# A change to a kernel

A Trainium2 kernel in raw Bass. Each change is traced through the code before it is run; then its result is given, and at the end why.

## The inputs

From the reference program:

~~~python
kernel_name = 'mk_seq_postln_d1_jaxref_r8_fe7d10'
~~~

The reference program's inputs, by name, type and shape:

~~~text
L0_attn_x: float32 [2, 1024, 128]
L0_attn_W_in: float32 [128, 512]
L0_attn_conv_w: float32 [256, 1, 4]
L0_attn_conv_b: float32 [256]
L0_attn_W_x: float32 [256, 32]
L0_attn_W_dt: float32 [256, 256]
L0_attn_b_dt: float32 [256]
L0_attn_A_log: float32 [16]
L0_attn_D: float32 [256]
L0_attn_W_out: float32 [256, 128]
L0_ffn_w_g: float32 [128, 8]
L0_ffn_c_fc: float32 [8, 128, 512]
L0_ffn_c_proj: float32 [8, 512, 128]
~~~

## The kernel

This version passes the check below. Parts that the changes do not touch are left out, as marked.

~~~python
from contextlib import ExitStack
import numpy as np
import concourse.bass as bass
from concourse import mybir
from concourse.alu_op_type import AluOpType as ALU
F32 = mybir.dt.float32
BF16 = mybir.dt.bfloat16
U32 = mybir.dt.uint32
ACT = mybir.ActivationFunctionType
AX = mybir.AxisListType
P = 128
BATCH, SEQ, D_MODEL = 2, 1024, 128
D_INNER, D_STATE, D_CONV = 256, 16, 4
TOKENS = BATCH * SEQ
DT = D_INNER // P
CH = 512
NCH = SEQ // CH
NQ = TOKENS // CH
TILES = TOKENS // P
TPC = CH // P
PAD = D_CONV - 1
N_EXP, TOP_K, D_HID = 8, 2, 512
HT = D_HID // P
NEG_INF = -1000000000.0
CAPACITY = int(TOP_K * 1.25 * TOKENS / N_EXP)
CAPACITY += CAPACITY % 2
SLOT_TILES = CAPACITY // P
assert SLOT_TILES * P == CAPACITY
SLOTS = N_EXP * CAPACITY
ROW = D_MODEL + 2
ROW_TO, ROW_WEIGHT = D_MODEL, D_MODEL + 1
RESULTS = TOP_K * TOKENS
NOWHERE = 4 * RESULTS
CLEARS = 8
PAIRS = N_EXP // 2
HALF = CAPACITY // 2
ROW_SETS = 4
RUNS = TOP_K * TILES
EPS = 1e-05
GROUPS = NQ
WIDE = D_MODEL + N_EXP
LAST = NQ * D_STATE - 1
RING = 3
PRODUCTS = 4
C_SLOTS, C_PAIR = 4, 2
class Tally:
    def __init__(self):
        self.n = 0
    def up(self, k=1):
        self.n += k
        return self.n
def layer_program(nc, x, W_in, channel_values, conv_rows, W_x, W_dt, A_log, W_out, w_g, c_fc, c_proj, out):
    with ExitStack() as ctx:
        def sb(name, shape, dt=F32):
            return ctx.enter_context(nc.sbuf_tensor(name, shape, dt))
        def sem(name):
# ... lines 57 to 62 stand in the diff
        w_conv = sb("w_conv", [P, D_CONV, D_INNER])
        channel_sb = sb("channel_sb", [P, DT, D_CONV + 3])
        conv_w_sb = channel_sb[:, :, 0:D_CONV]
# ... lines 66 to 72 left out
        w_out_sb = sb("w_out_sb", [P, DT, D_MODEL])
# ... lines 74 to 76 left out
        w_g_sb = sb("w_g_sb", [P, N_EXP])
# ... lines 78 to 85 left out
        KEEP_AT, OFFSET_AT = N_EXP, N_EXP + TOP_K * N_EXP * (1 + TPC)
        route_values = sb("route_values", [P, OFFSET_AT + TOP_K * TPC])
        def route_parts(values):
            return (values[:, 0:N_EXP], values[:, KEEP_AT:OFFSET_AT],
                    values[:, OFFSET_AT:OFFSET_AT + TOP_K * TPC].rearrange("p (k j) -> p k j", k=TOP_K))
        blank = sb("blank", [P, SLOTS // P // CLEARS, ROW])
        zeros = sb("zeros", [P, RESULTS // P // CLEARS * D_MODEL])
        x_tok = sb("x_tok", [P, TILES, D_MODEL])
        x_chan = sb("x_chan", [P, BATCH, PAD + SEQ])
        x_in = sb("x_in", [P, DT, PAD + NCH * CH])
        z_tok = sb("z_tok", [P, TILES - TPC, D_INNER])
# ... lines 97 to 102 left out
        bc_parts = sb("bc_parts", [P, TOKENS], BF16)
# ... lines 104 to 109 left out
        product = sb("product", [P, PRODUCTS, DT, CH])
        c_wide = sb("c_wide", [P, C_SLOTS * C_PAIR, CH])
        carry = sb("carry", [P, D_STATE, DT])
        sent = sb("sent", [P, TOP_K, TILES, ROW])
        x1 = sent[:, 0, :, 0:D_MODEL]
        final = x_tok
        squares = sb("squares", [P, TPC, D_MODEL])
        sum_squares = sb("sum_squares", [P, TILES])
        epsilon = sb("epsilon", [P, 1])
        half_var = sb("half_var", [P, TILES])
        log_var1 = sb("log_var1", [P, TILES])
        rstd1 = sb("rstd1", [P, TILES])
        newton1 = sb("newton1", [P, TPC])
        logits = sb("logits", [P, TILES, N_EXP])
        sorted_logits = sb("sorted_logits", [P, TILES, N_EXP])
        sorted_experts = sb("sorted_experts", [P, TILES, N_EXP], U32)
        marks = sb("marks", [P, TOP_K + 1, N_EXP, 1 + TPC], BF16)
        marks_sum = sb("marks_sum", [P, TOP_K, N_EXP, 1 + TPC], BF16)
# ... lines 128 to 133 left out
        weight = sb("weight", [P, TOP_K, TPC])
        ranks = sb("ranks", [P, TOP_K + 1, N_EXP, TPC])
        rank = sb("rank", [P, TOP_K + 1, TPC])
# ... lines 137 to 152 stand in the diff
        rows_in = c_wide[:, :, :].rearrange("p k t -> p (k t)")[:, 0:ROW_SETS * SLOT_TILES * ROW].rearrange(
            "p (e s d) -> p e s d", e=ROW_SETS, d=ROW)
# ... lines 155 to 160 stand in the diff
        def y_part(j, d):
            at = j % 2 * D_INNER + d * P
            return psum[:, Y_BANK + j // 2, at:at + P]
        def out_tile(q, j):
            return psum[:, W_BANKS[j // 2], (j % 2) * WIDE:(j % 2 + 1) * WIDE]
        RANKS_AT, RANKS = 2 * WIDE, (TOP_K + 1) * N_EXP * TPC
        def ranks_psum(q):
            at = psum[:, W_BANKS[JOB[f"rank{q}"][0]], RANKS_AT:RANKS_AT + RANKS]
            return at.rearrange("p (k e j) -> p k e j", k=TOP_K + 1, e=N_EXP)
# ... lines 170 to 172 left out
        def x_of(q, k=PAD):
            b, c = divmod(q, NCH)
# ... lines 175 to 187 left out
        in_projected = [sem(f"in_projected{q}") for q in range(NCH)]
        z_projected = [sem(f"z_projected{q}") for q in range(NCH)]
# ... lines 190 to 217 left out
        dve_step = sem("dve_step")
        act_step = sem("act_step")
# ... lines 220 to 235 left out
        x1_ready = sem("x1_ready")
# ... lines 237 to 243 left out
        exps_ready = sem("exps_ready")
        slots_ready = sem("slots_ready")
        blanks_made = sem("blanks_made")
# ... lines 247 to 255 stand in the diff
        proj_loaded = [sem(f"proj_loaded{i}") for i in range(2)]
        rows_loaded = [sem(f"rows_loaded{i}") for i in range(ROW_SETS)]
        rows_turned = sem("rows_turned")
        rows_chan_ready = sem("rows_chan_ready")
        fc_done = sem("fc_done")
        hidden_ready = sem("hidden_ready")
        proj_done = sem("proj_done")
        rows_out_ready = sem("rows_out_ready")
        tags_copied = sem("tags_copied")
        result_tagged = sem("result_tagged")
# ... lines 266 to 279 stand in the diff
                ("bc3", 1), ("dt3a", 0), ("dt3b", 1), ("y1a", 0), ("y1b", 1), ("out1a", 0), ("out1b", 1), ("rank1", 1),
                ("y2a", 0), ("y2b", 1), ("out2a", 0), ("out2b", 1), ("rank2", 1),
                ("out3a", 0), ("out3b", 1), ("rank3", 2)]
        JOB = {name: (bank, sum(b == bank for _, b in JOBS[:k])) for k, (name, bank) in enumerate(JOBS)}
# ... lines 284 to 300 left out
        def _(sp):
            for q in range(NQ):
                sp.dma_start(x_tok[:, TPC * q:TPC * (q + 1), :], x_rows[:, TPC * q:TPC * (q + 1), :]).then_inc(x_loaded[q], 16)
                if q == 0:
                    sp.dma_start(w_in_sb[:, :], W_in).then_inc(w_in_loaded, 16)
            sp.dma_start(w_out_sb[:, :, :], W_out.rearrange("(t p) m -> p t m", p=P)).then_inc(w_late_loaded, 16)
            sp.dma_start(w_g_sb[:, :], w_g).then_inc(w_late_loaded, 16)
            blank_slots = slot_rows.rearrange("(g p r) d -> g p (r d)", g=CLEARS, p=P)
            blank_results = result_rows.rearrange("(g p r) d -> g p (r d)", g=CLEARS, p=P)
            def clear(g):
                sp.dma_start(blank_slots[g], blank[:, :, :].rearrange("p r d -> p (r d)")).then_inc(rows_cleared, 16)
                sp.dma_start(blank_results[g], zeros[:, :]).then_inc(rows_cleared, 16)
            def load_first(g, i):
                sp.dma_start(fc_sb[:, i, :], c_fc[bass.ds(2 * g + i, 1), :, :].rearrange("e p m -> p (e m)")).then_inc(fc_loaded[i], 16)
            def load_second(g, i):
                sp.dma_start(proj_sb[:, i, :, :],
                             c_proj[bass.ds(2 * g + i, 1), :, :].rearrange("e (h p) m -> p (e h) m", p=P)).then_inc(proj_loaded[i], 16)
            def load_rows(e):
                sp.dma_start(rows_in[:, e % ROW_SETS, :, :],
                             slot_rows[e * CAPACITY:(e + 1) * CAPACITY, :].rearrange("(s p) d -> p s d", p=P)).then_inc(rows_loaded[e % ROW_SETS], 16)
            def store_c(q):
                sp.wait_ge(bc_rows_ready, q + 1)
                sp.dma_start(c_rows[q], bc_sb[D_STATE:2 * D_STATE, :]).then_inc(c_stored, 16)
            def load_c(m):
                q, k = divmod(m, D_STATE // C_PAIR)
                i = m % C_SLOTS
                sp.wait_ge(c_stored, 16 * (q + 1))
                if m >= C_SLOTS:
                    sp.wait_ge(product_ready, C_PAIR * (m - C_SLOTS + 1))
                sp.dma_start(c_wide[:, i * C_PAIR:(i + 1) * C_PAIR, :].rearrange("p n t -> p (n t)"),
                             c_rows[q, k * C_PAIR:(k + 1) * C_PAIR, :].rearrange("n t -> (n t)").partition_broadcast(P)
                             ).then_inc(c_loaded[i], 16)
            def place_parts(q):
                at = slice(q * CH, (q + 1) * CH)
                sp.wait_ge(bc_split, 2 * q)
                sp.dma_start(bc_parts[64:96, at], bc_middle[64:96, :]).then_inc(bc_taken, 16)
                sp.dma_start(bc_parts[96:, at], bc_low[96:, :]).then_inc(bc_taken, 16)
            store_c(0)
            for m in range(NQ * D_STATE // C_PAIR):
# ... lines 340 to 342 left out
                if m % (D_STATE // C_PAIR) == 6 and m // (D_STATE // C_PAIR) < NQ - 1:
                    place_parts(m // (D_STATE // C_PAIR) + 1)
                if m == C_SLOTS - 1:
# ... lines 346 to 351 stand in the diff
            sp.wait_ge(seconds_sent, 16 * TILES)
            sp.wait_ge(firsts_sent, 16 * TILES)
            for e in range(ROW_SETS):
                load_rows(e)
            for e in range(2, N_EXP):
                sp.wait_ge(fc_done, HT * (e - 1))
                load_first(e // 2, e % 2)
                if e + 2 < N_EXP:
                    sp.wait_ge(rows_turned, e - 1)
                    sp.wait_ge(tags_copied, e - 1)
# ... lines 362 to 379 stand in the diff
        def _(pe):
            pe.wait_ge(ident_made, 2)
            def turn_x(q):
# ... lines 383 to 385 left out
                for j in range(TPC):
                    last = nc.tensor.transpose(psum[:, W_BANKS[q % 2], j * P:(j + 1) * P], x_tok[:, TPC * q + j, :], ident[:, :])
                last.then_inc(x_turned, 1)
# ... lines 389 to 394 left out
            def project_z(q, half, bank):
                if q == NQ - 1:
                    return nc.tensor.matmul(psum[:, bank, :], w_in_sb[:, (DT + half) * P:(DT + half + 1) * P], x_of(q), start=True, stop=True)
                b, c = divmod(q, NCH)
                for j in range(2):
                    t = PAD + c * CH + (2 * half + j) * P
                    last = nc.tensor.matmul(psum[:, bank, j * D_INNER:(j + 1) * D_INNER], x_chan[:, b, t:t + P], w_in_sb[:, D_INNER:],
                                            start=True, stop=True)
                return last
            def project_bc(q, bank):
                pe.wait_ge(u_ready, DT * (q + 1))
                for k in range(DT):
                    last = nc.tensor.matmul(psum[:, bank, :], w_x4[:, k, :, :].rearrange("p a b -> p (a b)"),
                                            u[:, k, q * CH:(q + 1) * CH], start=(k == 0), stop=(k == DT - 1))
                return last
            def project_dt(q, r, bank):
                for k in range(DT):
                    last = nc.tensor.matmul(psum[:, bank, :], w_dt_sb[:, k, r * P:(r + 1) * P],
                                            u[:, k, q * CH:(q + 1) * CH], start=(k == 0), stop=(k == DT - 1))
                return last
# ... lines 415 to 461 left out
            def add_to_y(U):
# ... lines 463 to 472 left out
                for j in range(TPC):
                    for d in range(DT):
                        last = nc.tensor.matmul(y_part(j, d), product[:, i, d, j * P:(j + 1) * P], ident[:, :], is_transpose=True,
# ... lines 476 to 488 left out
            def conv_job(q, d, taps):
                bank, made = job_bank(f"conv{q}{'ab'[d]}")
                for k in taps:
                    last = nc.tensor.matmul(psum[:, bank, :], w_conv[:, k, d * P:(d + 1) * P], x_of(q, k),
# ... lines 493 to 498 left out
            def turn_y(q):
                pe.wait_ge(gated, 2 * (q + 1))
                for d in range(DT):
                    bank, made = job_bank(f"y{q}{'ab'[d]}")
                    for j in range(TPC):
                        last = nc.tensor.transpose(psum[:, bank, j * P:(j + 1) * P], z_tok[:, TPC * q + j, d * P:(d + 1) * P], ident[:, :])
                    last.then_inc(made, 1)
            def project_out(q, pair):
                if q == NQ - 1:
                    pe.wait_ge(gated, 2 * q + pair + 1)
                    rows = z_last
                else:
# ... lines 511 to 513 left out
                    rows = y_chan
                bank, made = job_bank(f"out{q}{'ab'[pair]}")
                b, c = divmod(q, NCH)
                for j in range(2 * pair, 2 * pair + 2):
# ... lines 518 to 520 left out
                    last = nc.tensor.matmul(out_tile(q, j), x_chan[:, b, t:t + P], center[:, :], start=False, stop=True)
                last.then_inc(made, 1)
            def count_choices(q):
                bank, made = job_bank(f"rank{q}")
                pe.wait_ge(chosen_ready, q + 1)
                at = ranks_psum(q)
# ... lines 527 to 535 left out
            for k in range(DT):
                last = nc.tensor.matmul(psum[:, W_BANKS[1], k * WIDE:(k + 1) * WIDE], w_out_t[:, k, :], center[:, :], start=True, stop=True)
# ... lines 538 to 593 left out
            def turn_rows(g, i):
                e = 2 * g + i
                pe.wait_ge(rows_loaded[e % ROW_SETS], 16 * (e // ROW_SETS + 1))
                if not (isinstance(e, int) and e == 0):
                    pe.wait_ge(rows_chan_ready, e)
                for s in range(SLOT_TILES):
                    last = nc.tensor.transpose(psum[:, s // TPC, (s % TPC) * P:(s % TPC + 1) * P], rows_in[:, e % ROW_SETS, s, 0:D_MODEL], ident[:, :])
                last.then_inc(rows_turned, 1)
            def first_layer(g, i):
                e = 2 * g + i
                first = isinstance(e, int) and e == 0
                pe.wait_ge(fc_loaded[i], 16 * (g + 1))
                pe.wait_ge(rows_chan_ready, e + 1)
                for h in range(HT):
                    if not (first and h < 2):
                        pe.wait_ge(hidden_ready, HT * e + h - 1)
                    for s in range(2):
# ... lines 611 to 636 stand in the diff
            for _ in range(30):
                nc.tensor.transpose(psum[:, 2, 0:P], ident[:, :], ident[:, :])
            turn_rows(0, 0)
            first_layer(0, 0)
            turn_rows(0, 1)
# ... lines 642 to 657 stand in the diff
            act.dma_start(channel_sb[:, :, :], channel_values).then_inc(vectors_loaded, 16)
            act.dma_start(a_log_sb[:, :], A_log.partition_broadcast(P)).then_inc(vectors_loaded, 16)
            act.dma_start(w_x_sb[:, :, :], W_x.rearrange("(t p) m -> p t m", p=P)).then_inc(w_mid_loaded, 16)
# ... lines 661 to 665 left out
            nc.scalar.activation(selector[:, :, :], pick[:, 0:D_STATE].unsqueeze(2).to_broadcast([P, D_STATE, P]),
# ... lines 667 to 714 left out
            def decays(U):
                q, n = divmod(U, D_STATE)
                for d in range(DT):
# ... lines 718 to 721 left out
                    nc.scalar.activation(psum[:, A_BANK + d, :], dt[:, q % 2, d, :], ACT.Exp,
                                         scale=a_neg[:, n:n + 1]).then_inc(decay_ready, 1)
# ... lines 724 to 732 left out
            def take_bc(q):
                rows, taken = job_made(f"bc{q}")
# ... lines 735 to 739 left out
            def take_dt_job(q, d):
                rows, taken = job_made(f"dt{q}{'ab'[d]}")
# ... lines 742 to 755 left out
            def take_conv(q, d):
                rows, taken = job_made(f"conv{q}{'ab'[d]}")
                nc.scalar.activation(u[:, d, q * CH:(q + 1) * CH], rows, ACT.Identity, bias=conv_b_sb[:, d:d + 1]).then_inc(taken, 1)
            def take_z(q, half):
                rows, taken = job_made(f"z{q}{'ab'[half]}")
# ... lines 761 to 775 left out
            def copy_y(q):
                for d in range(DT):
                    rows, taken = job_made(f"y{q}{'ab'[d]}")
                    nc.scalar.activation(y_chan[:, d, :], rows, ACT.Copy).then_inc(taken, 1)
            def take_out(q, pair):
                act.wait_ge(logits_copied, 2 * q + pair + 1)
                rows, taken = job_made(f"out{q}{'ab'[pair]}")
                tiles = slice(TPC * q + 2 * pair, TPC * q + 2 * pair + 2)
# ... lines 784 to 787 left out
            def square(q):
                for j in range(TPC):
# ... lines 790 to 794 left out
                    nc.scalar.activation(squares[:, j, :], residual(q, j), ACT.Square, scale=D_MODEL ** -0.5,
                                         accum_out=sum_squares[:, t:t + 1]).then_inc(squared, 1)
            def guess_root(q):
                tiles = slice(TPC * q, TPC * (q + 1))
# ... lines 799 to 810 left out
            def copy_sent(q):
                act.wait_ge(x1_ready, TPC * (q + 1))
                tiles = slice(TPC * q, TPC * (q + 1))
# ... lines 814 to 873 left out
            def activate_hidden(g, i):
                e = 2 * g + i
                first = isinstance(g, int) and g == 0
                if not first:
                    act.wait_ge(proj_done, e - 1)
                for h in range(HT):
                    act.wait_ge(fc_done, HT * e + h + 1)
                    nc.scalar.activation(hidden[i][:, h, :].rearrange("p (s k) -> p s k", s=2),
                                         psum[:, 2 + 2 * (h % 2):4 + 2 * (h % 2), 0:HALF], ACT.Gelu).then_inc(hidden_ready, 1)
            for i in range(2):
                activate_hidden(0, i)
# ... lines 885 to 907 stand in the diff
            nc.gpsimd.memset(ident[:, :], 0.0).then_inc(ident_made, 1)
            gp.wait_ge(ident_made, 1)
# ... lines 910 to 912 left out
            for base in (0, 64, 96):
                gp.wait_ge(gp_step, step.up())
                nc.gpsimd.affine_select(out=pick[:, :], in_=pick[:, :], compare_op=ALU.not_equal, fill=1.0, base=-base,
                                        pattern=[[-1, 2 * D_STATE]], channel_multiplier=1).then_inc(pick_made if base == 96 else gp_step, 1)
            gp.wait_ge(w_mid_loaded, 32)
            nc.gpsimd.tensor_copy(w_x4[:, :, :, :], w_x_sb[:, :, :].unsqueeze(2).to_broadcast([P, DT, 4, 2 * D_STATE])).then_inc(w_x4_ready, 1)
            gp.wait_ge(vectors_loaded, 16 * 2)
            for d in range(DT):
                nc.gpsimd.tensor_tensor(diag_d[:, d, :], ident[:, :], d_sb[:, d:d + 1].to_broadcast([P, P]), ALU.mult).then_inc(diag_ready, 1)
            nc.gpsimd.tensor_scalar(center[:, 0:D_MODEL], ident[:, :], 1.0, -1.0 / D_MODEL, ALU.mult, ALU.add).then_inc(center_made, 1)
            gp.wait_ge(conv_rows_loaded, 16)
            gp.wait_ge(w_in_loaded, 16)
            nc.gpsimd.tensor_tensor(w_conv[:, :, :], conv_rows_sb[:, :, :],
                                    w_in_sb[:, 0:D_INNER].unsqueeze(1).to_broadcast([P, D_CONV, D_INNER]), ALU.mult).then_inc(w_conv_made, 1)
            nc.gpsimd.memset(blank[:, :, :], 0.0).then_inc(gp_step, 1)
            gp.wait_ge(gp_step, step.up())
            nc.gpsimd.memset(blank[:, :, ROW_TO:ROW_TO + 1], float(NOWHERE)).then_inc(blanks_made, 1)
            nc.gpsimd.memset(zeros[:, :], 0.0).then_inc(blanks_made, 1)
            nc.gpsimd.memset(upto[:, :], 1.0).then_inc(gp_step, 1)
            nc.gpsimd.memset(minus_upto[:, :], -1.0).then_inc(gp_step, 1)
            gp.wait_ge(gp_step, step.up(2))
            for rows in (upto, minus_upto):
                nc.gpsimd.affine_select(out=rows[:, :], in_=rows[:, :], compare_op=ALU.is_ge, fill=0.0, base=0,
# ... lines 936 to 939 left out
            nc.gpsimd.iota(numbers, pattern=[[1, N_EXP]], base=0, channel_multiplier=0,
                           allow_small_or_imprecise_dtypes=True).then_inc(consts_made, 1)
            for k, offset in enumerate((-1, CAPACITY)):
                nc.gpsimd.memset(offsets[:, k, :], float(4 * SLOTS + offset)).then_inc(consts_made, 1)
# ... lines 944 to 959 left out
            def split_bc(q):
                at = slice(q * CH, (q + 1) * CH)
# ... lines 962 to 979 left out
            def chain(ins):
                ins.then_inc(gp_step, 1)
                gp.wait_ge(gp_step, step.up())
            def score(q):
                tiles = slice(TPC * q, TPC * (q + 1))
# ... lines 985 to 1009 left out
            def scatter(k, j):
# ... lines 1011 to 1014 left out
                if k == 0:
                    gp.wait_ge(x1_ready, TPC * (q + 1))
                    if q:
                        gp.wait_ge(seconds_sent, 16 * TPC * q)
                else:
                    gp.wait_ge(sent_copied, q + 1)
                gp.indirect_dma_start(out=slot_rows, out_offset=bass.IndirectOffsetOnAxis(ap=scatter_at[:, k, j:j + 1], axis=0),
                                      in_=sent[:, k, j, :], in_offset=None, bounds_check=SLOTS - 1,
                                      oob_is_err=False).then_inc(seconds_sent if k else firsts_sent, 16)
            def scatter_some(q, first, count):
                for i in range(first, first + count):
                    scatter(i // TPC, TPC * q + i % TPC)
            for U in range(LAST + 1):
# ... lines 1028 to 1036 left out
                if q:
# ... lines 1038 to 1043 left out
                    if q == 1 and n == PLACE[q]:
                        gp.wait_ge(rows_cleared, 16 * 2 * CLEARS)
                        gp.wait_ge(sent_tagged, 1)
# ... lines 1047 to 1049 left out
                        scatter_some(q - 2, n + 1, 1)
            scatter_some(NQ - 2, 2, RUNS // NQ - 2)
            score(NQ - 1)
# ... lines 1053 to 1074 stand in the diff
            nc.vector.memset(x_in[:, :, 0:PAD], 0.0).then_inc(pads_made, 1)
            nc.vector.memset(x_chan[:, :, 0:PAD], 0.0).then_inc(pads_made, 1)
            def chain(ins):
                ins.then_inc(dve_step, 1)
                dve.wait_ge(dve_step, step.up())
# ... lines 1080 to 1082 left out
            def convolve(q):
                for d in range(DT):
                    dve.wait_ge(x_in_ready, DT * q + d + 1)
                    nc.vector.tensor_scalar(u[:, d, q * CH:(q + 1) * CH], x_in[:, d, q * CH:(q + 1) * CH],
                                            conv_w_sb[:, d, 0:1], conv_b_sb[:, d:d + 1], ALU.mult, ALU.add).then_inc(dve_step, 1)
                for k in range(1, D_CONV):
                    first = step.up(DT) - DT
                    for d in range(DT):
                        dve.wait_ge(dve_step, first + d + 1)
                        part = u[:, d, q * CH:(q + 1) * CH]
                        nc.vector.scalar_tensor_tensor(part, x_in[:, d, q * CH + k:(q + 1) * CH + k], conv_w_sb[:, d, k:k + 1], part,
                                                       ALU.mult, ALU.add).then_inc(conv_done if k == PAD else dve_step, 1)
            def split_bc():
                at = slice(0, CH)
                dve.wait_ge(first_parts_ready, 1)
                dve.wait_ge(bc_rows_ready, 1)
                chain(nc.vector.tensor_tensor(bc_rest[64:, :], bc_sb[64:, :], bc_parts[64:, at], ALU.subtract))
                chain(nc.vector.tensor_copy(bc_parts[64:, at], bc_rest[64:, :]))
                nc.vector.tensor_tensor(bc_parts[96:, at], bc_rest[96:, :], bc_parts[96:, at], ALU.subtract).then_inc(first_bc_taken, 1)
# ... lines 1102 to 1143 left out
            def sort(q):
                for pair in range(2):
                    bank, before = JOB[f"out{q}{'ab'[pair]}"]
                    dve.wait_ge(w_made[bank], before + 1)
                    tiles = slice(TPC * q + 2 * pair, TPC * q + 2 * pair + 2)
# ... lines 1149 to 1153 left out
                first = step.up(TPC) - TPC
                for j in range(TPC):
                    at = TPC * q + j
# ... lines 1157 to 1162 left out
            def mark(q):
                tiles = slice(TPC * q, TPC * (q + 1))
# ... lines 1165 to 1198 left out
            def rank_of(q):
                if q == NQ - 1:
                    return rank[:, :, :]
                at = OFFSET_AT + TOP_K * TPC
                return route_psum(q)[:, at:at + (TOP_K + 1) * TPC].rearrange("p (k j) -> p k j", j=TPC)
            def kept_of(q):
                if q == NQ - 1:
                    return kept[:, :, :]
                at = OFFSET_AT + (2 * TOP_K + 1) * TPC
# ... lines 1208 to 1211 left out
            def place(q):
                tiles = slice(TPC * q, TPC * (q + 1))
# ... lines 1214 to 1220 left out
            def place_weights(q):
                bank, _ = JOB[f"rank{q}"]
                tiles = slice(TPC * q, TPC * (q + 1))
                dve.wait_ge(weight_ready, q + 1)
                nc.vector.tensor_tensor(sent[:, :, tiles, ROW_WEIGHT], weight[:, :, :], kept_of(q), ALU.mult).then_inc(w_taken[bank], 1)
            for d in range(DT):
                dve.wait_ge(soft_ready, d + 1)
                dve.wait_ge(act_step, 4 + 3 * d)
                nc.vector.tensor_tensor(dt[:, 0, d, :], dt[:, 0, d, :], soft[:, d, :], ALU.add).then_inc(dt_ready, 1)
                dve.wait_ge(dt_ready, d + 1)
                nc.vector.tensor_tensor(dtu[:, 0, d, :], dt[:, 0, d, :], u[:, d, 0:CH], ALU.mult).then_inc(dtu_ready, 1)
# ... lines 1232 to 1253 left out
            dve.wait_ge(c_loaded[U // C_PAIR % C_SLOTS], 16 * (U // C_PAIR // C_SLOTS + 1))
            dve.wait_ge(scanned, DT * (U + 1))
            dve.wait_ge(summed, DT * (U - PRODUCTS + 1))
            nc.vector.tensor_tensor(product[:, U % PRODUCTS, d, :], state[:, U % RING, d, :], c_wide[:, U % (C_SLOTS * C_PAIR), :],
                                    ALU.mult).then_inc(last_product_ready, 1)
            for half in range(2):
                gate_last(half)
            sort(NQ - 1)
            mark(NQ - 1)
            take_ranks(NQ - 1)
# ... lines 1264 to 1288 stand in the diff
                nc.vector.tensor_scalar(tags[:, bass.ds(e, 1), :, :].rearrange("p a s k -> p (a s) k"),
                                        rows_in[:, e % ROW_SETS, :, ROW_TO:ROW], 1.0, None, ALU.mult).then_inc(tags_copied, 1)
                if not (isinstance(g, int) and g == 0):
                    dve.wait_ge(fc_done, HT * (e - 1))
                nc.vector.tensor_copy(rows_chan[:, i, :], psum[:, 0:2, :].rearrange("p b c -> p (b c)")[:, 0:CAPACITY]).then_inc(rows_chan_ready, 1)
            def copy_results(g, i):
                e = 2 * g + i
                if not (isinstance(g, int) and g == 0):
# ... lines 1297 to 1309 stand in the diff
                nc.vector.tensor_tensor(rows_out[:, i, :, :],
                                        psum[:, 6:8, :].rearrange("p b (j d) -> p (b j) d", d=D_MODEL)[:, 0:SLOT_TILES, :],
# ... lines 1312 to 1342 stand in the diff
    from concourse.bass_utils import run_bass_kernel_spmd
    columns = [np.asarray(a).reshape(D_INNER, -1) for a in (L0_attn_conv_w, L0_attn_conv_b, L0_attn_b_dt, L0_attn_D)]
    channel_values = np.concatenate(columns, axis=1).reshape(DT, P, D_CONV + 3).transpose(1, 0, 2)
# ... lines 1346 to 1350 left out
    args = [nc.dram_tensor(name, a.shape, mybir.dt.from_np(a.dtype), kind="ExternalInput").ap() for name, a in arrays.items()]
    args.append(nc.dram_tensor("out", (BATCH, SEQ, D_MODEL), F32, kind="ExternalOutput").ap())
    layer_program(nc, *args)
    result = run_bass_kernel_spmd(nc, [arrays], core_ids=[0])
    return result.results[0]["out"]
~~~

## The check

Each version is built for the chip and then run in the instruction-level simulator with its race detector on. The run must end, and the outputs must be finite and agree with the reference within bounds. A version can fail by a data race, a semaphore race, a deadlock, NaN or inf, wrong values, a read of memory that it has not written, or a refusal by the build. The simulator fills memory that was never written with NaN and refuses most reads of bytes that still belong to an earlier tile. The race detector takes semaphore waits and drains, with what follows from them, as order. Queue order serves between TensorE's matmuls and transposes, except in the row-tile case below; on another engine it does not order a compute instruction's write after an earlier compute instruction's read, whatever the distance. It also counts as data races, when nothing orders them, two engines on one PSUM bank and 32-partition quadrant, reads included; two matmuls from different row tiles of one tiling mode into one bank and quadrant; and two Pool instructions in which different Q7 cores both read or both write the same 16 partitions, the cores being counted from each operand's start partition. A wait on an engine's compute instruction covers its earlier compute instructions. Most reads of SBUF or PSUM bytes last written under another tensor's name are refused, padding included.

## Change 1, to the kernel above

~~~diff
--- before.py
+++ after.py
@@ -57,6 +57,7 @@
             return ctx.enter_context(nc.semaphore(name))
         slot_rows = nc.dram_tensor("slot_rows", [SLOTS, ROW], F32, kind="Internal").ap()
         result_rows = nc.dram_tensor("result_rows", [RESULTS, D_MODEL], F32, kind="Internal").ap()
+        last_rows = nc.dram_tensor("last_rows", [TOKENS, D_MODEL], F32, kind="Internal").ap()
         c_rows = nc.dram_tensor("c_rows", [NQ, D_STATE, CH], F32, kind="Internal").ap()
         w_in_sb = sb("w_in_sb", [P, 2 * D_INNER])
         conv_rows_sb = sb("conv_rows_sb", [P, D_CONV, D_INNER])
@@ -137,16 +138,18 @@
         kept = sb("kept", [P, TOP_K, TPC])
         slot_base = sb("slot_base", [P, TOP_K, TPC])
         scatter_at = sb("scatter_at", [P, TOP_K, TILES], U32)
-        stats = sb("stats", [P, TILES, 6])
-        moments = sb("moments", [P, TILES, 2])
+        late_squares = sb("late_squares", [P, TPC // 2, D_MODEL])
+        sum_squares2 = sb("sum_squares2", [P, TILES])
+        half_var2 = sb("half_var2", [P, TILES])
         log_var = sb("log_var", [P, TILES])
         rstd = sb("rstd", [P, TILES])
         newton = sb("newton", [P, TILES])
-        shift = sb("shift", [P, TILES])
         fc_sb = sb("fc_sb", [P, 2, D_HID])
         proj_sb = sb("proj_sb", [P, 2, HT, D_MODEL])
+        proj_sums = sb("proj_sums", [P, N_EXP, HT])
         tags = sb("tags", [P, N_EXP, SLOT_TILES, 2])
         result_at = sb("result_at", [P, 2, SLOT_TILES], U32)
+        behind = sb("behind", [P, SLOT_TILES])
         result_weight = sb("result_weight", [P, 2, SLOT_TILES])
         hidden = [t[:, :, :].rearrange("p a b -> p (a b)")[:, 0:HT * CAPACITY].rearrange("p (h s) -> p h s", h=HT)
                   for t in (u, z_tok)]
@@ -155,6 +158,7 @@
         rows_chan = product[:, 0:2, :, :].rearrange("p a b c -> p a (b c)")[:, :, 0:CAPACITY]
         rows_out = state[:, 0:2, :, :].rearrange("p a b (j d) -> p a (b j) d", d=D_MODEL)[:, :, 0:SLOT_TILES, :]
         results = c_wide[:, :, :].rearrange("p k (j d) -> p (k j) d", d=D_MODEL)
+        last_results = product[:, 2:4, :, :].rearrange("p a b (j d) -> p (a b j) d", d=D_MODEL)
         psum = ctx.enter_context(nc.psum_tensor("psum", [P, 8, CH], F32))
         Y_BANK, B_BANK, A_BANK = 0, 2, 4
         W_BANKS = [6, 7, B_BANK]
@@ -247,9 +251,17 @@
         rows_cleared = sem("rows_cleared")
         firsts_sent = sem("firsts_sent")
         seconds_sent = sem("seconds_sent")
-        shift2_ready = sem("shift2_ready")
+        rstd2_refined = sem("rstd2_refined")
         late_out_ready = sem("late_out_ready")
-        first_added = sem("first_added")
+        pool_out_ready = sem("pool_out_ready")
+        early_squared = sem("early_squared")
+        late_squared = sem("late_squared")
+        all_added = sem("all_added")
+        results_added = sem("results_added")
+        last_cleared = sem("last_cleared")
+        last_sent = sem("last_sent")
+        last_loaded = [sem(f"last_loaded{g}") for g in range(NQ)]
+        proj_centered = sem("proj_centered")
         last_proj_done = sem("last_proj_done")
         last_rows_out_ready = sem("last_rows_out_ready")
         fc_loaded = [sem(f"fc_loaded{i}") for i in range(2)]
@@ -266,14 +278,13 @@
         results_sent = [sem(f"results_sent{i}") for i in range(2)]
         results_loaded = [[sem(f"results{k}_loaded{g}") for g in range(NQ)] for k in range(TOP_K)]
         sent_tagged = sem("sent_tagged")
-        moments2_ready = sem("moments2_ready")
         rstd2_ready = sem("rstd2_ready")
         out_ready = sem("out_ready")
         out_stored = sem("out_stored")
         block = ctx.enter_context(nc.Block())
         x_rows = x.rearrange("b (j p) d -> p (b j) d", p=P)
         out_rows = out.rearrange("b (j p) d -> p (b j) d", p=P)
-        LAST_BANKS = [[0, 1, 6, 7, 2], [3, 4, 5, 0, 1]]
+        LAST_BANKS = [0, 1, 6, 7]
         JOBS = [("bc1", 0), ("dt1a", 1), ("dt1b", 0), ("conv2a", 1), ("conv2b", 0), ("z2a", 1), ("z2b", 0), ("z3a", 1), ("z3b", 0),
                 ("bc2", 1), ("dt2a", 0), ("dt2b", 1), ("y0a", 0), ("y0b", 1), ("out0a", 0), ("out0b", 1), ("conv3a", 0), ("rank0", 1),
                 ("conv3b", 0),
@@ -346,6 +357,9 @@
                     sp.wait_ge(blanks_made, 2)
                 if C_SLOTS <= m < C_SLOTS + CLEARS:
                     clear(m - C_SLOTS)
+                if C_SLOTS + CLEARS <= m < C_SLOTS + CLEARS + CLEARS // 2:
+                    blank_last = last_rows.rearrange("(g p r) d -> g p (r d)", g=CLEARS // 2, p=P)
+                    sp.dma_start(blank_last[m - C_SLOTS - CLEARS], zeros[:, :]).then_inc(last_cleared, 16)
                 if m in (16, 18):
                     load_first(0, (m - 16) // 2)
                     load_second(0, (m - 16) // 2)
@@ -362,18 +376,26 @@
                     load_rows(e + 2)
                 sp.wait_ge(proj_done, e - 1)
                 load_second(e // 2, e % 2)
-            for i in range(2):
-                sp.wait_ge(results_sent[i], 16 * SLOT_TILES * PAIRS)
+            sp.wait_ge(rows_turned, N_EXP)
+            sp.wait_ge(tags_copied, N_EXP)
+            sp.wait_ge(results_sent[0], 16 * SLOT_TILES * PAIRS)
+            sp.wait_ge(results_sent[1], 16 * SLOT_TILES * (PAIRS - 1))
             in_order = result_rows.rearrange("(k j p) d -> p (k j) d", k=TOP_K, p=P)
-            for g, k in ((0, 0), (1, 0), (0, 1), (2, 0), (1, 1), (3, 0), (2, 1), (3, 1)):
-                at = slice(k * TILES + TPC * g, k * TILES + TPC * (g + 1))
-                sp.dma_start(results[:, at, :], in_order[:, at, :]).then_inc(results_loaded[k][g], 16)
             for g in range(GROUPS):
-                if g < NCH:
-                    sp.wait_ge(out_ready, TPC * (g + 1))
+                for k in range(TOP_K):
+                    at = slice(k * TILES + TPC * g, k * TILES + TPC * (g + 1))
+                    sp.dma_start(results[:, at, :], in_order[:, at, :]).then_inc(results_loaded[k][g], 16)
+            sp.wait_ge(last_sent, 16 * SLOT_TILES)
+            last_in_order = last_rows.rearrange("(j p) d -> p j d", p=P)
+            for g in range(GROUPS):
+                at = slice(TPC * g, TPC * (g + 1))
+                sp.dma_start(last_results[:, at, :], last_in_order[:, at, :]).then_inc(last_loaded[g], 16)
+            for g in range(GROUPS):
+                sp.wait_ge(out_ready, TPC // 2 * (g + 1))
+                if g < GROUPS - 1:
+                    sp.wait_ge(pool_out_ready, g + 1)
                 else:
-                    sp.wait_ge(out_ready, TPC * NCH + TPC // 2 * (g - NCH + 1))
-                    sp.wait_ge(late_out_ready, TPC // 2 * (g - NCH + 1))
+                    sp.wait_ge(late_out_ready, 1)
                 sp.dma_start(out_rows[:, TPC * g:TPC * (g + 1), :], final[:, TPC * g:TPC * (g + 1), :]).then_inc(out_stored, 16)
             sp.wait_ge(out_stored, 16 * GROUPS)
         @block.tensor
@@ -611,26 +633,33 @@
                         last = nc.tensor.matmul(psum[:, 2 + 2 * (h % 2) + s, 0:HALF], fc_sb[:, i, h * P:(h + 1) * P],
                                                 rows_chan[:, i, s * HALF:(s + 1) * HALF], start=True, stop=True)
                     last.then_inc(fc_done, 1)
-            def second_layer(g, i):
-                e = 2 * g + i
-                pe.wait_ge(proj_loaded[i], 16 * (g + 1))
+            def second_layer(e):
+                i = e % 2
+                pe.wait_ge(proj_centered, e + 1)
                 pe.wait_ge(hidden_ready, HT * (e + 1))
-                last_pair = isinstance(g, int) and g == PAIRS - 1
-                if not (last_pair and i == 1 or isinstance(e, int) and e == 0):
+                if e:
                     pe.wait_ge(rows_out_ready, e)
-                if last_pair:
-                    pe.wait_ge(hidden_ready, HT * N_EXP)
                 for s in range(SLOT_TILES):
-                    bank, at = (LAST_BANKS[i][s], 0) if last_pair else (6 + s // TPC, s % TPC)
-                    if last_pair and i == 1 and bank < 2:
-                        pe.wait_ge(last_rows_out_ready, bank + 1)
                     for h in range(HT):
-                        last = nc.tensor.matmul(psum[:, bank, at * P:(at + 1) * P], hidden[i][:, h, s * P:(s + 1) * P],
+                        last = nc.tensor.matmul(psum[:, 6 + s // TPC, s % TPC * P:(s % TPC + 1) * P], hidden[i][:, h, s * P:(s + 1) * P],
                                                 proj_sb[:, i, h, :], start=(h == 0), stop=(h == HT - 1))
-                    if last_pair:
-                        last.then_inc(last_proj_done, 1)
-                if not last_pair:
-                    last.then_inc(proj_done, 1)
+                last.then_inc(proj_done, 1)
+            def last_second_layer(e):
+                i = e % 2
+                pe.wait_ge(proj_centered, e + 1)
+                if i == 0:
+                    pe.wait_ge(rows_out_ready, e)
+                    pe.wait_ge(rows_chan_ready, N_EXP)
+                for s in range(SLOT_TILES):
+                    k = SLOT_TILES * i + s
+                    if k >= len(LAST_BANKS):
+                        pe.wait_ge(last_rows_out_ready, k - len(LAST_BANKS) + 1)
+                    for h in range(HT):
+                        if s == 0:
+                            pe.wait_ge(hidden_ready, HT * e + h + 1)
+                        last = nc.tensor.matmul(psum[:, LAST_BANKS[k % len(LAST_BANKS)], 0:P], hidden[i][:, h, s * P:(s + 1) * P],
+                                                proj_sb[:, i, h, :], start=(h == 0), stop=(h == HT - 1))
+                    last.then_inc(last_proj_done, 1)
             pe.wait_ge(x1_ready, TILES)
             pe.wait_ge(ranks_taken, NQ)
             pe.wait_ge(firsts_sent, 16 * TILES)
@@ -642,16 +671,16 @@
             def expert_pair(g):
                 first_layer(g, 1)
                 turn_rows(g + 1, 0)
-                second_layer(g, 0)
+                second_layer(2 * g)
                 first_layer(g + 1, 0)
                 turn_rows(g + 1, 1)
-                second_layer(g, 1)
+                second_layer(2 * g + 1)
             expert_pair(0)
             for g in range(1, PAIRS - 1):
                 expert_pair(g)
+            last_second_layer(N_EXP - 2)
             first_layer(PAIRS - 1, 1)
-            second_layer(PAIRS - 1, 0)
-            second_layer(PAIRS - 1, 1)
+            last_second_layer(N_EXP - 1)
         @block.scalar
         def _(act):
             step = Tally()
@@ -885,23 +914,30 @@
             for g in range(1, PAIRS):
                 for i in range(2):
                     activate_hidden(g, i)
-            def inverse_root(tiles, ready, value, done):
-                act.wait_ge(ready, value)
-                nc.scalar.activation(log_var[:, tiles], moments[:, tiles, 1], ACT.Ln, scale=-2.0).then_inc(act_step, 1)
+            def square_results(g):
+                act.wait_ge(all_added, g + 1)
+                for j in range(TPC // 2):
+                    t = TPC * g + j
+                    nc.scalar.activation(squares[:, j, :], final[:, t, :], ACT.Square, scale=D_MODEL ** -0.5,
+                                         accum_out=sum_squares2[:, t:t + 1]).then_inc(early_squared, 1)
+            def inverse_root(g):
+                tiles = slice(TPC * g, TPC * (g + 1))
+                act.wait_ge(early_squared, TPC // 2 * (g + 1))
+                act.wait_ge(late_squared, TPC // 2 * (g + 1))
+                nc.scalar.activation(log_var[:, tiles], sum_squares2[:, tiles], ACT.Ln, bias=epsilon[:, :]).then_inc(act_step, 1)
                 act.wait_ge(act_step, step.up())
-                nc.scalar.activation(rstd[:, tiles], log_var[:, tiles], ACT.Exp, scale=-0.5).then_inc(done, 1)
-            def normalize(rows, g, done, count=TPC):
-                for j in range(TPC * g, TPC * g + count):
-                    nc.scalar.activation(rows[:, j, :], rows[:, j, :], ACT.Identity, scale=rstd[:, j:j + 1],
-                                         bias=shift[:, j:j + 1]).then_inc(done, 1)
+                nc.scalar.activation(rstd[:, tiles], log_var[:, tiles], ACT.Exp, scale=-0.5).then_inc(rstd2_ready, 1)
+            def normalize(g):
+                act.wait_ge(rstd2_refined, g + 1)
+                for t in range(TPC * g, TPC * g + TPC // 2):
+                    nc.scalar.activation(final[:, t, :], final[:, t, :], ACT.Identity, scale=rstd[:, t:t + 1]).then_inc(out_ready, 1)
             act.preload_act_table_set("natural_log_exp_and_others")
             for g in range(GROUPS):
-                inverse_root(slice(TPC * g, TPC * (g + 1)), moments2_ready, g + 1, rstd2_ready)
+                square_results(g)
+                inverse_root(g)
                 if g:
-                    act.wait_ge(shift2_ready, g)
-                    normalize(final, g - 1, out_ready, TPC if g - 1 < NCH else TPC // 2)
-            act.wait_ge(shift2_ready, GROUPS)
-            normalize(final, GROUPS - 1, out_ready, TPC // 2)
+                    normalize(g - 1)
+            normalize(GROUPS - 1)
         @block.gpsimd
         def _(gp):
             step = Tally()
@@ -1053,22 +1089,29 @@
             add_exps(NQ - 1)
             weigh(NQ - 1)
             scatter_some(NQ - 1, 0, RUNS // NQ)
-            for g in range(PAIRS):
-                for i in range(2):
-                    last_pair = g == PAIRS - 1
-                    if not last_pair:
-                        gp.wait_ge(rows_out_ready, 2 * g + i + 1)
-                    for s in range(SLOT_TILES):
-                        if last_pair:
-                            gp.wait_ge(last_rows_out_ready, SLOT_TILES * i + s + 1)
+            for e in range(N_EXP):
+                i = e % 2
+                last_pair = e >= N_EXP - 2
+                if not last_pair:
+                    gp.wait_ge(rows_out_ready, e + 1)
+                if e == N_EXP - 1:
+                    gp.wait_ge(last_cleared, 16 * CLEARS // 2)
+                for s in range(SLOT_TILES):
+                    if last_pair:
+                        gp.wait_ge(last_rows_out_ready, SLOT_TILES * i + s + 1)
+                    if e < N_EXP - 1:
                         gp.indirect_dma_start(out=result_rows, out_offset=bass.IndirectOffsetOnAxis(ap=result_at[:, i, s:s + 1], axis=0),
                                               in_=rows_out[:, i, s, :], in_offset=None, bounds_check=RESULTS - 1,
                                               oob_is_err=False).then_inc(results_sent[i], 16)
-            gp.wait_ge(x1_ready, TILES)
-            for g in range(GROUPS):
-                tiles = slice(TPC * g, TPC * (g + 1))
-                gp.wait_ge(results_loaded[0][g], 16)
-                nc.gpsimd.tensor_tensor(final[:, tiles, :], x1[:, tiles, :], results[:, tiles, :], ALU.add).then_inc(first_added, 1)
+                    else:
+                        gp.indirect_dma_start(out=last_rows, out_offset=bass.IndirectOffsetOnAxis(ap=result_at[:, i, s:s + 1], axis=0),
+                                              in_=rows_out[:, i, s, :], in_offset=None, bounds_check=TOKENS - 1,
+                                              oob_is_err=False).then_inc(last_sent, 16)
+            for g in range(GROUPS - 1):
+                gp.wait_ge(rstd2_refined, g + 1)
+                tiles = slice(TPC * g + TPC // 2, TPC * (g + 1))
+                nc.gpsimd.tensor_tensor(final[:, tiles, :], final[:, tiles, :],
+                                        rstd[:, tiles].unsqueeze(2).to_broadcast([P, TPC // 2, D_MODEL]), ALU.mult).then_inc(pool_out_ready, 1)
         @block.vector
         def _(dve):
             step = Tally()
@@ -1264,25 +1307,12 @@
             place(NQ - 1)
             share(NQ - 1)
             place_weights(NQ - 1)
-            def take_moments(rows, g):
-                tiles = slice(TPC * g, TPC * (g + 1))
-                for j in range(TPC * g, TPC * (g + 1)):
-                    nc.vector.bn_stats(stats[:, j, :], rows[:, j, :]).then_inc(dve_step, 1)
-                first = step.up(TPC) - TPC
-                for j in range(TPC):
-                    dve.wait_ge(dve_step, first + j + 1)
-                    nc.vector.bn_aggr(moments[:, TPC * g + j, :], stats[:, TPC * g + j, :]).then_inc(dve_step, 1)
-                dve.wait_ge(dve_step, step.up(TPC))
-                return nc.vector.tensor_scalar(moments[:, tiles, 1], moments[:, tiles, 1], EPS, -0.5, ALU.add, ALU.mult)
-            def refine(tiles, ready, value, done):
-                dve.wait_ge(ready, value)
-                nc.vector.tensor_tensor(newton[:, tiles], rstd[:, tiles], rstd[:, tiles], ALU.mult).then_inc(dve_step, 1)
-                dve.wait_ge(dve_step, step.up())
-                nc.vector.tensor_tensor(newton[:, tiles], newton[:, tiles], moments[:, tiles, 1], ALU.mult).then_inc(dve_step, 1)
-                dve.wait_ge(dve_step, step.up())
-                nc.vector.scalar_tensor_tensor(rstd[:, tiles], newton[:, tiles], 1.5, rstd[:, tiles], ALU.add, ALU.mult).then_inc(dve_step, 1)
-                dve.wait_ge(dve_step, step.up())
-                nc.vector.scalar_tensor_tensor(shift[:, tiles], moments[:, tiles, 0], -1.0, rstd[:, tiles], ALU.mult, ALU.mult).then_inc(done, 1)
+            def center_proj(e):
+                i = e % 2
+                dve.wait_ge(proj_loaded[i], 16 * (e // 2 + 1))
+                chain(nc.vector.tensor_reduce(proj_sums[:, e, :], proj_sb[:, i, :, :], axis=AX.X, op=ALU.add))
+                nc.vector.scalar_tensor_tensor(proj_sb[:, i, :, :], proj_sums[:, e, :].unsqueeze(2).to_broadcast([P, HT, D_MODEL]),
+                                               -1.0 / D_MODEL, proj_sb[:, i, :, :], ALU.mult, ALU.add).then_inc(proj_centered, 1)
             def copy_turned(g, i):
                 e = 2 * g + i
                 dve.wait_ge(rows_turned, e + 1)
@@ -1297,13 +1327,17 @@
                     dve.wait_ge(results_sent[i], 16 * SLOT_TILES * g)
                 dve.wait_ge(tags_copied, e + 1)
                 tag = tags[:, bass.ds(e, 1), :, :].rearrange("p a s k -> p (a s) k")
-                nc.vector.tensor_scalar(result_at[:, i, :], tag[:, :, 0], 1.0, None, ALU.mult).then_inc(result_tagged, 1)
+                if isinstance(e, int) and e == N_EXP - 1:
+                    chain(nc.vector.tensor_scalar(behind[:, :], tag[:, :, 0], float(TOKENS), -float(TOKENS), ALU.is_ge, ALU.mult))
+                    nc.vector.tensor_tensor(result_at[:, i, :], tag[:, :, 0], behind[:, :], ALU.add).then_inc(result_tagged, 1)
+                else:
+                    nc.vector.tensor_scalar(result_at[:, i, :], tag[:, :, 0], 1.0, None, ALU.mult).then_inc(result_tagged, 1)
                 nc.vector.tensor_scalar(result_weight[:, i, :], tag[:, :, 1], 1.0, None, ALU.mult).then_inc(result_tagged, 1)
                 dve.wait_ge(result_tagged, 2 * (e + 1))
                 if isinstance(g, int) and g == PAIRS - 1:
                     for s in range(SLOT_TILES):
                         dve.wait_ge(last_proj_done, SLOT_TILES * i + s + 1)
-                        nc.vector.tensor_scalar(rows_out[:, i, s, :], psum[:, LAST_BANKS[i][s], 0:P],
+                        nc.vector.tensor_scalar(rows_out[:, i, s, :], psum[:, LAST_BANKS[(SLOT_TILES * i + s) % len(LAST_BANKS)], 0:P],
                                                 result_weight[:, i, s:s + 1], None, ALU.mult).then_inc(last_rows_out_ready, 1)
                     return
                 dve.wait_ge(proj_done, e + 1)
@@ -1312,31 +1346,54 @@
                                         result_weight[:, i, :].unsqueeze(2).to_broadcast([P, SLOT_TILES, D_MODEL]),
                                         ALU.mult).then_inc(rows_out_ready, 1)
             for i in range(2):
+                center_proj(i)
+            for i in range(2):
                 copy_turned(0, i)
-            for i in range(2):
-                copy_turned(1, i)
-                copy_results(0, i)
-            for g in range(2, PAIRS):
-                for i in range(2):
-                    copy_turned(g, i)
-                    copy_results(g - 1, i)
+            for e in range(2, N_EXP):
+                copy_turned(e // 2, e % 2)
+                copy_results((e - 2) // 2, e % 2)
+                center_proj(e)
             for i in range(2):
                 copy_results(PAIRS - 1, i)
             for g in range(GROUPS):
                 tiles = slice(TPC * g, TPC * (g + 1))
+                dve.wait_ge(results_loaded[0][g], 16)
+                nc.vector.tensor_tensor(final[:, tiles, :], x1[:, tiles, :], results[:, tiles, :], ALU.add).then_inc(results_added, 1)
+            for g in range(GROUPS):
+                tiles = slice(TPC * g, TPC * (g + 1))
                 dve.wait_ge(results_loaded[1][g], 16)
-                dve.wait_ge(first_added, g + 1)
-                chain(nc.vector.tensor_tensor(final[:, tiles, :], final[:, tiles, :],
-                                              results[:, TILES + TPC * g:TILES + TPC * (g + 1), :], ALU.add))
-                take_moments(final, g).then_inc(moments2_ready, 1)
-                if g:
-                    refine(slice(TPC * (g - 1), TPC * g), rstd2_ready, g, shift2_ready)
-            refine(slice(TPC * (GROUPS - 1), TILES), rstd2_ready, GROUPS, shift2_ready)
-            for g in range(NCH, GROUPS):
-                dve.wait_ge(shift2_ready, g + 1)
-                for j in range(TPC * g + TPC // 2, TPC * (g + 1)):
-                    nc.vector.tensor_scalar(final[:, j, :], final[:, j, :], rstd[:, j:j + 1], shift[:, j:j + 1],
-                                            ALU.mult, ALU.add).then_inc(late_out_ready, 1)
+                dve.wait_ge(results_added, g + 1)
+                nc.vector.tensor_tensor(final[:, tiles, :], final[:, tiles, :], results[:, TILES + TPC * g:TILES + TPC * (g + 1), :],
+                                        ALU.add).then_inc(results_added, 1)
+            def add_last(g):
+                tiles = slice(TPC * g, TPC * (g + 1))
+                dve.wait_ge(results_added, GROUPS + g + 1)
+                dve.wait_ge(last_loaded[g], 16)
+                nc.vector.tensor_tensor(final[:, tiles, :], final[:, tiles, :], last_results[:, tiles, :], ALU.add).then_inc(all_added, 1)
+                dve.wait_ge(all_added, g + 1)
+                for j in range(TPC // 2):
+                    t = TPC * g + TPC // 2 + j
+                    nc.vector.scalar_tensor_tensor(late_squares[:, j, :], final[:, t, :], 1.0 / D_MODEL, final[:, t, :], ALU.mult, ALU.mult,
+                                                   accum_out=sum_squares2[:, t:t + 1]).then_inc(late_squared, 1)
+            def refine(g):
+                tiles = slice(TPC * g, TPC * (g + 1))
+                dve.wait_ge(early_squared, TPC // 2 * (g + 1))
+                dve.wait_ge(late_squared, TPC // 2 * (g + 1))
+                nc.vector.tensor_scalar(half_var2[:, tiles], sum_squares2[:, tiles], EPS, -0.5, ALU.add, ALU.mult).then_inc(dve_step, 1)
+                step.up()
+                dve.wait_ge(rstd2_ready, g + 1)
+                chain(nc.vector.tensor_tensor(newton[:, tiles], rstd[:, tiles], rstd[:, tiles], ALU.mult))
+                chain(nc.vector.tensor_tensor(newton[:, tiles], newton[:, tiles], half_var2[:, tiles], ALU.mult))
+                nc.vector.scalar_tensor_tensor(rstd[:, tiles], newton[:, tiles], 1.5, rstd[:, tiles], ALU.add, ALU.mult).then_inc(rstd2_refined, 1)
+            add_last(0)
+            for g in range(GROUPS):
+                if g + 1 < GROUPS:
+                    add_last(g + 1)
+                refine(g)
+            tiles = slice(TILES - TPC // 2, TILES)
+            dve.wait_ge(rstd2_refined, GROUPS)
+            nc.vector.tensor_tensor(final[:, tiles, :], final[:, tiles, :], rstd[:, tiles].unsqueeze(2).to_broadcast([P, TPC // 2, D_MODEL]),
+                                    ALU.mult).then_inc(late_out_ready, 1)
 def kernel(L0_attn_x, L0_attn_W_in, L0_attn_conv_w, L0_attn_conv_b, L0_attn_W_x, L0_attn_W_dt, L0_attn_b_dt,
            L0_attn_A_log, L0_attn_D, L0_attn_W_out, L0_ffn_w_g, L0_ffn_c_fc, L0_ffn_c_proj):
     import concourse.bacc as bacc
~~~

### Trace

1. The hunks in order.
 - `last_rows` [2048,128] is added in DRAM.
 - SBUF gains `late_squares`, `sum_squares2`, `half_var2`, `proj_sums` and `behind`. It loses `stats`, `moments` and `shift`.
 - `last_results` views `product[:, 2:4]`. About ten semaphores are added net.
 - `LAST_BANKS` becomes [0,1,6,7].
 - SP clears `last_rows`, changes its waits before loading results, loads `last_results`, and waits on new output semaphores.
 - PE waits on `proj_centered` and gets `last_second_layer`.
 - ACT squares, takes the root and normalizes half of each group.
 - Pool sends expert 7 to `last_rows` and multiplies late halves.
 - DVE centers `proj_sb`, rebases expert 7's tags, makes all the adds and refines the root.

2. Constants: CAPACITY 640, SLOT_TILES 5, TILES 16, TPC 4, HT 4, HALF 320, NOWHERE 16384. New SBUF per partition is 1024+64+64+128+20 = 1300 bytes against 576 removed, so growth is small. The full total cannot be formed.

3. Is `last_rows` fully written before it is read? `zeros` holds 4096/128/8·128 = 512 columns. `blank_last` has g=4, p=128, r=4, also 512 columns. It is issued at m = 12..15, after SP's `blanks_made` wait at m=3. Four DMAs give 64, and Pool waits `16 * CLEARS // 2` = 64 before expert 7's scatters. SP reads after `last_sent` ≥ 80, which is 5 scatters of 16. The clears, scatters and loads are ordered.

4. Are the indices right? `result_rows` is read as `(k j p)`, so a tag is k·2048 + token. `behind` is −2048 where tag ≥ 2048, giving the token in either case. A blank slot gives 16384−2048 = 14336, beyond TOKENS−1, and is dropped. A token chooses an expert at most once, so destinations are unique. Expert 7's places in `result_rows` stay at their cleared zeros, and the third add supplies the value. The `chain` orders `behind` before its read, and `result_tagged` still rises by 2 per expert.

5. Result loads overwrite `c_wide`, which holds `rows_in` (4·5·130 = 2600 columns). SP waits `rows_turned` ≥ 8 and `tags_copied` ≥ 8, covering both readers. It waits `results_sent[0]` ≥ 320 (experts 0,2,4,6) and `results_sent[1]` ≥ 240 (1,3,5). These are all the scatters into `result_rows`. Expert 7's `copy_results` waits `results_sent[1]` ≥ 240, still reachable and sufficient to reuse `rows_out[:,1]` and `result_at[:,1]`.

6. `last_results` occupies product slots 2 and 3, while `rows_chan` is slots 0 and 1. Its size is 2·2·4 = 16 tiles. The old readers are PE's `add_to_y` transposes and matmuls, issued before the expert work. SP's waits on `rows_turned` cover those earlier PE instructions. No overlap remains.

7. Can the new `center_proj` in DVE's loop deadlock? DVE order is cp0, cp1, ct0, ct1, then ct(e), cr(e−2), cp(e) for e = 2..7, then cr6, cr7.
 - e=2: cp2 needs `load_second(2)`. SP needs `fc_done` ≥ 4, `rows_turned` ≥ 1, `tags_copied` ≥ 1 and `proj_done` ≥ 1. PE reaches second0 after first1 and turn2. First1 needs ct1 and turn2 needs `rows_chan_ready` ≥ 2; both are earlier on DVE.
 - e=4: cp4 needs `proj_done` ≥ 3. Second2 needs cp2 and cr1, both earlier.
 - e=7: ct7 needs turn7, after first6, which needs ct6. cp7 needs `proj_done` ≥ 6, and second5 needs cr4 and cp5. SP's last `fc_done` wait is 24, met by first5.
 The stream advances.

8. `last_second_layer(6)` stands before first7. It waits `proj_centered` ≥ 7 (cp6), `rows_out_ready` ≥ 6 (cr5) and `rows_chan_ready` ≥ 8 (ct7). At k=4 it waits `last_rows_out_ready` ≥ 1, from cr6. Does cr6 depend on first7? It follows cp7, which does not need first7, and `results_sent[0]` ≥ 240, from experts 0,2,4. There is no cycle.

9. PSUM banks: k=0..9 use 0,1,6,7,0,1,6,7,0,1. k=4 waits 1, k=5 waits 2, k=8 waits 5, k=9 waits 6. Each is the DVE read of k−4. The first use of 0/1 is guarded by ct7 and of 6/7 by cr5. First7 uses banks 2..5 with its `hidden_ready` waits, so removing the `HT * N_EXP` wait leaves nothing bare. DVE's index `(5*i+s) % 4` matches. Per-h waits at s=0 cover all four hidden slices for later s.

10. `proj_sb` is rewritten in place. The reduce is chained, and PE waits `proj_centered`. The next DMA to that slot waits `proj_done` ≥ e−1, which follows the centered matmul. ACT may refill `hidden[1]` for expert 7 at `proj_done` ≥ 6, after second5.

11. Does dropping the mean change values? Each projection row is centered over its 128 outputs, and weighting by a token scalar keeps zero mean. The printed `project_out` applies `center` to the residual, and x1 is its rms-scaled result, seen through `square` and `ACT.Square`. The variance is therefore the mean square. ACT uses scale 128^−0.5 and DVE uses (x/128)·x, giving the same quantity. The Newton step uses −0.5(var+EPS) and 1.5, correctly.

12. `final` is `x_tok`. The Pool wait on `x1_ready` went away. DVE's route is `rows_turned`, after PE's `x1_ready` ≥ 16, and PE's own reads of `x_tok` precede it. In `results_added`, the first loop makes 4; the second loop waits g+1 and `add_last` waits 5+g, all reachable.

13. `late_squares` is reused by `add_last(1)` before `refine(0)`. Is that a bare write after write? The wait `all_added` ≥ 2 falls on a DVE instruction issued after group 0's squares, and a wait covers earlier instructions, so it is ordered. ACT's `squares` reuse passes `early_squared` ≥ 2(g+1) in `inverse_root`.

14. Tail handshake: ACT g=1 needs `all_added` ≥ 2 and `late_squared` ≥ 4, both issued before `refine(0)`. `refine(0)` needs `early_squared` ≥ 2 and `rstd2_ready` ≥ 1, done before ACT's g=1. At the last trip, `refine(3)` needs `rstd2_ready` ≥ 4, and `normalize(2)` needs only 3 refinements. The unwaited `half_var2` increment is tallied with `step.up()`, and the next chain's total covers it.

15. Output: ACT makes 2 per group, Pool groups 0..2 and DVE tiles 14–15. SP's waits are 2(g+1), g+1 and 1, with no half missed. Pool's multiply follows `rstd2_refined`, which covers the adds and late squares, and touches no PSUM.

16. Forecast: no fault is met. The riskiest access is the write of bank 0 at k=4 while DVE drains expert 6, closed by `pe.wait_ge(last_rows_out_ready, k - len(LAST_BANKS) + 1)`. The remaining doubt is the unseen space total and the builder's handling of `accum_out` on `scalar_tensor_tensor`.

Verdict before the run: it passes the check (chance of passing: 84 in 100).

### Result

The version passed the check. It also gave the right result on a Trainium2 chip.

## Why change 1 passed

A near version failed with a data race:

~~~text
RaceCondition: Single-core race (core 0)
WRITE(proj_sums) without proper synchronization with prior op READ(proj_sums) which is DVE instruction #317, but this WRITE is only synchronized with DVE instructions through #316.
Prior Instruction I-4162 : DVE TensorScalarPtr wait:S[dve_step]>=73 out=[dt.float32@proj_sb_set:[[1024, 128], [1, 512]]] in=[dt.float32@proj_sums_set:[[4, 128], [1, 4], [0, 128]], -0.0078125, dt.float32@proj_sb_set:[[1024, 128], [1, 512]]] op0=AluOpType.mult reverse0=False op1=AluOpType.add reverse1=False apply_transpose=False is_tensor_scalar_addr=False is_scalar_tensor_tensor=True is_tensor_tensor_scan=False negate_second_output=False  update:S[proj_centered]++1
[cut]
~~~

From that version to this one:

~~~diff
--- before.py
+++ after.py
@@ -147,5 +147,5 @@
         fc_sb = sb("fc_sb", [P, 2, D_HID])
         proj_sb = sb("proj_sb", [P, 2, HT, D_MODEL])
-        proj_sums = sb("proj_sums", [P, HT])
+        proj_sums = sb("proj_sums", [P, N_EXP, HT])
         tags = sb("tags", [P, N_EXP, SLOT_TILES, 2])
         result_at = sb("result_at", [P, 2, SLOT_TILES], U32)
@@ -1311,6 +1311,6 @@
                 i = e % 2
                 dve.wait_ge(proj_loaded[i], 16 * (e // 2 + 1))
-                chain(nc.vector.tensor_reduce(proj_sums[:, :], proj_sb[:, i, :, :], axis=AX.X, op=ALU.add))
-                nc.vector.scalar_tensor_tensor(proj_sb[:, i, :, :], proj_sums[:, :].unsqueeze(2).to_broadcast([P, HT, D_MODEL]),
+                chain(nc.vector.tensor_reduce(proj_sums[:, e, :], proj_sb[:, i, :, :], axis=AX.X, op=ALU.add))
+                nc.vector.scalar_tensor_tensor(proj_sb[:, i, :, :], proj_sums[:, e, :].unsqueeze(2).to_broadcast([P, HT, D_MODEL]),
                                                -1.0 / D_MODEL, proj_sb[:, i, :, :], ALU.mult, ALU.add).then_inc(proj_centered, 1)
             def copy_turned(g, i):
~~~

The easiest place to break is `center_proj`. DVE runs `center_proj(0)` and `center_proj(1)` back to back, and between them stands only `dve.wait_ge(proj_loaded[i], 16 * (e // 2 + 1))`, a wait on a DMA. The chain on `dve_step` covers the first call's reduce, but not its `scalar_tensor_tensor`, which updates `proj_centered`; DVE never waits on that semaphore. With `proj_sums[:, e, :]` each expert has its own four columns, so the second reduce writes bytes that the first call does not read.

The near version had one `[P, HT]` tile. Its message says that the WRITE of `proj_sums` is ordered only through DVE instruction #316, while the READ is #317, I-4162, `wait:S[dve_step]>=73`, `update:S[proj_centered]++1`. The pair is likely `center_proj(0)`'s update and `center_proj(1)`'s reduce, because the message's writer is cut. For later experts, `dve.wait_ge(result_tagged, 2 * (e + 1))` in the intervening `copy_results` waits on a DVE instruction issued after the previous centering, so it would have ordered that pair.

The deciding rule is the check's, borne out by the message: queue order on DVE does not order a write after an earlier read. Whether the near version harms a chip is not run.

The trace in hindsight. The pass was forecast on sound but incomplete grounds. Step 10 came nearest, with "The reduce is chained, and PE waits `proj_centered`", yet it asked only about `proj_sb` and not about the second reduce overwriting `proj_sums` under the first centering's read. Step 16 therefore named the bank 0 reuse at k=4 as riskiest; its count holds (4 − 4 + 1 = 1), but the near run failed elsewhere. Steps 7 to 9 and 14 recount correctly. Step 11 leans on left-out lines for x1's scaling and zero mean. The result settles step 16's doubts about space and `accum_out` on `scalar_tensor_tensor`; the chip run also gave the right result.

To carry over. When a helper called several times in a row on DVE fills a scratch tile and then reads it, check whether any wait between two calls covers the read, or whether each call has its own slice. A chain on the producer covers the producer and the engine's earlier compute instructions, not the read issued after it.
